# A change to a kernel

A Trainium2 kernel in raw Bass. Each change is traced through the code before it is run; then its result is given, and at the end why.

## The inputs

From the reference program:

~~~python
kernel_name = 'mk_decoder_preln_d2_seqx_r8_7bdd04'
~~~

The reference program's inputs, by name, type and shape:

~~~text
x: float32 [2, 512, 128]
ctx_1024: float32 [2, 154, 128]
L0_attn_w_qkv: float32 [3072, 128]
L0_attn_w_out: float32 [128, 1024]
L0_xattn_Wq: float32 [128, 128]
L0_xattn_bq: float32 [128]
L0_xattn_Wk: float32 [128, 128]
L0_xattn_bk: float32 [128]
L0_xattn_Wv: float32 [128, 128]
L0_xattn_bv: float32 [128]
L0_xattn_Wo: float32 [128, 128]
L0_xattn_bo: float32 [128]
L0_ffn_w_gate: float32 [352, 128]
L0_ffn_w_up: float32 [352, 128]
L0_ffn_w_down: float32 [128, 352]
L1_attn_Wq: float32 [6, 128, 128]
L1_attn_bq: float32 [6, 128]
L1_attn_Wk: float32 [6, 128, 128]
L1_attn_bk: float32 [6, 128]
L1_attn_Wv: float32 [6, 128, 128]
L1_attn_bv: float32 [6, 128]
L1_attn_Wo: float32 [6, 128, 128]
L1_attn_bo: float32 [6, 128]
L1_attn_omega: float32 [6, 8, 8]
L1_attn_g1: float32 [6, 128]
L1_attn_be1: float32 [6, 128]
L1_attn_W1: float32 [6, 128, 512]
L1_attn_bf1: float32 [6, 512]
L1_attn_W2: float32 [6, 512, 128]
L1_attn_bf2: float32 [6, 128]
L1_attn_g2: float32 [6, 128]
L1_attn_be2: float32 [6, 128]
L1_xattn_Wq: float32 [128, 128]
L1_xattn_bq: float32 [128]
L1_xattn_Wk: float32 [128, 128]
L1_xattn_bk: float32 [128]
L1_xattn_Wv: float32 [128, 128]
L1_xattn_bv: float32 [128]
L1_xattn_Wo: float32 [128, 128]
L1_xattn_bo: float32 [128]
L1_ffn_Wqkv: float32 [6, 128, 3072]
L1_ffn_q_scale: float32 [6, 64]
L1_ffn_k_scale: float32 [6, 64]
L1_ffn_Wo: float32 [6, 1024, 128]
L1_ffn_ln_g: float32 [6, 128]
L1_ffn_ln_b: float32 [6, 128]
L1_ffn_W1: float32 [6, 128, 682]
L1_ffn_b1: float32 [6, 682]
L1_ffn_W2: float32 [6, 341, 128]
L1_ffn_b2: float32 [6, 128]
~~~

## The kernel

This version passes the check below. Parts that the changes do not touch are left out, as marked.

~~~python
import math
from contextlib import ExitStack
import concourse.bass as bass
from concourse import mybir
F32 = mybir.dt.float32
BF16 = mybir.dt.bfloat16
I32 = mybir.dt.int32
ALU = mybir.AluOpType
ACT = mybir.ActivationFunctionType
AX = mybir.AxisListType.X
B, T, C = 2, 512, 128
N = B * T
# ... lines 13 to 15 left out
H, D = 16, 64
NP = H // 2
# ... lines 18 to 23 left out
HS, DS = 16, 8
DFF = 512
LAYERS = 6
# ... lines 27 to 34 left out
    def mark(self, key=None):
        self.n += 1
        if key is not None:
            assert key not in self.seen, key
            self.seen.add(key)
            self.book[key] = self.n
        return self.sem, 1
    def at(self, key):
        return self.sem, self.book.get(key, 1)
def build(nc, A, out, book):
    nc.disable_value_cache = True
    with ExitStack() as c:
        def sb(name, shape, dt=F32):
            return c.enter_context(nc.sbuf_tensor(name, shape, dt))
        def sg(name):
            return Signal(book, name, c.enter_context(nc.semaphore(name)))
# ... lines 51 to 78 left out
        full = [sg(f"full{k}") for k in range(8)]
        free = [sg(f"free{k}") for k in range(8)]
        taken = [Signal(book, f"taken{k}", None) for k in range(8)]
        dve_step, act_step = sg("dve_step"), sg("act_step")
        first_in, second_in, third_in, stored = raw("first_in"), raw("second_in"), raw("third_in"), raw("stored")
        centred, squared, rooted, normed = sg("centred"), sg("squared"), sg("rooted"), sg("normed")
        x_new = sg("x_new")
# ... lines 86 to 91 left out
        def step(eng, sgn, ins):
            ins.then_inc(*sgn.mark(("step", sgn.n)))
            eng.wait_ge(*sgn.at(("step", sgn.n - 1)))
# ... lines 95 to 97 left out
        def norm_mean_pe(pe, key, b, bank, src, wait=()):
# ... lines 99 to 106 left out
        def norm_pe(pe, key, b, bank, src, wait=()):
# ... lines 108 to 113 left out
        def norm_mul_dve(dve, key, b, out_=None):
            dve.wait_ge(*rooted.at((key, b)))
            dve.tensor_tensor(xn[:, b, :] if out_ is None else out_, xc[:, b, :], rs[:, b, :], ALU.mult).then_inc(*normed.mark((key, b)))
        def norm_dve(dve, key, b, bank, src, out_=None):
# ... lines 118 to 123 left out
        def norm_root_act(act, key, b, bank, eps, scale=1.0):
            act.wait_ge(*full[bank].at((key, b, "var")))
            step(act, act_step, act.activation(rs[:, b, :], ps[:, bank, :], ACT.Ln, bias=eps5[:, eps:eps + 1], scale=scale))
            act.sem_inc(free[bank].mark()[0], 1)
            act.activation(rs[:, b, :], rs[:, b, :], ACT.Exp, scale=-0.5).then_inc(*rooted.mark((key, b)))
        def norm_act(act, key, b, bank, eps, scale=1.0):
            norm_sq_act(act, key, b, bank)
            norm_root_act(act, key, b, bank, eps, scale)
# ... lines 132 to 138 left out
        tab0 = ar(4, T)
        late_use = ar(4 * T + 2 * T)
        tab = late_use[:, 0:4 * T].rearrange("p (a b) -> p a b", a=4)
# ... lines 142 to 153 left out
        scl = ar(2)
# ... lines 155 to 166 left out
        high_out, rest_out, mid_out, parts_out = sg("high_out"), sg("rest_out"), sg("mid_out"), sg("parts_out")
        KW = 64 + WIN
        q_sq, k_sq, v_ready = sg("q_sq"), sg("k_sq"), sg("v_ready")
        q_part, k_part, roped, k_added = sg("q_part"), sg("k_part"), sg("roped"), sg("k_added")
        guarded, n_ready = sg("guarded"), sg("n_ready")
        q_norm, k_norm, k_raised, k_first = sg("q_norm"), sg("k_norm"), sg("k_raised"), sg("k_first")
        topped, subbed, exped, added, inverted = sg("topped"), sg("subbed"), sg("exped"), sg("added"), sg("inverted")
        scaled, turned, merged = sg("scaled"), sg("turned"), sg("merged")
        v2_in, zeroed = [raw(f"v2_in{hf}") for hf in range(2)], sg("zeroed")
        shifted = sg("shifted")
# ... lines 177 to 194 left out
        def src_of(key, b):
            return xn[:, b, :] if key == "A" else xsh[:, b, :]
# ... lines 197 to 207 left out
        def a_qk_pe(pe, key, b, p):
# ... lines 209 to 218 left out
            else:
                pe.wait_ge(*k_part.at((key, b, p - 2, 1)))
# ... lines 221 to 226 left out
        def a_proj_pe(pe, key, b, l2, hooks):
# ... lines 228 to 235 left out
            if l2:
                a_v_pe(pe, key, b, 3)
                if "up" in hooks:
                    hooks["up"]()
                a_ss_pe(pe, key, b, NP // 2 - 1)
                a_v_pe(pe, key, b, 4)
                if "down" in hooks:
                    hooks["down"]()
# ... lines 244 to 344 left out
        def a_steps_pe(pe, key, b, l2, late):
            for p in range(NP):
# ... lines 347 to 356 left out
                if p in late:
                    late[p]()
# ... lines 359 to 381 left out
        def attn_pe(pe, units, l2, hooks=lambda key, b: ({}, {})):
            a_head_pe(pe, *units[0], l2)
            for n, (key, b) in enumerate(units):
                early, late = hooks(key, b)
                a_proj_pe(pe, key, b, l2, early)
                a_steps_pe(pe, key, b, l2, late)
                a_tail_pe(pe, key, b, l2, units[n + 1] if n + 1 < len(units) else None)
        def a_v_act(act, key, b, i):
            hf, t, kv = i // NT, i % NT, V_BANK[i]
            act.wait_ge(*full[kv].at((key, b, "v", i)))
            act.activation(V[:, t, 512 * hf:512 * hf + 512], ps[:, kv, :], ACT.Copy).then_inc(*v_ready.mark((key, b, i)))
# ... lines 393 to 407 left out
        def a_proj_act(act, key, b, l2, hooks):
# ... lines 409 to 415 left out
            if l2:
                a_v_act(act, key, b, 3)
                if "up" in hooks:
                    hooks["up"]()
# ... lines 420 to 422 left out
                step(act, act_step, act.activation(rn, rn, ACT.Ln, scale=2.0 ** 20, bias=eps5[:, 7:8]))
                act.activation(rn, rn, ACT.Exp, scale=-0.5, bias=eps5[:, 3:4]).then_inc(*n_ready.mark((key, b)))
                act.wait_ge(*n_ready.at((key, b)))
                act.activation(high, rn, ACT.Copy).then_inc(*high_out.mark((key, b)))
# ... lines 427 to 432 left out
        def a_mid_act(act, key, b):
            act.wait_ge(*rest_out.at((key, b)))
            act.activation(mid, rest, ACT.Copy).then_inc(*mid_out.mark((key, b)))
        def a_k_norm_act(act, key, b, p):
# ... lines 437 to 439 left out
            act.activation(knr[:, p % 2, :], ps[:, 2, :], ACT.Copy).then_inc(*k_norm.mark((key, b, p)))
            if p == NP - 1:
                read(act, 2, k_norm, (key, b, p))
        def a_exp_act(act, key, b, p, l2):
            for h in range(2):
                i = 2 * (p % 2) + h
                act.wait_ge(*subbed.at((key, b, p, h)))
                act.activation(blocks(P[:, i, :]), shft[:, i, :].rearrange("p (j k) -> p j k", j=4), ACT.Exp,
                               scale=8.0 if l2 else D ** -0.5).then_inc(*exped.mark((key, b, p, h)))
        def a_merge_act(act, key, b, p):
            act.wait_ge(*full[6].at((key, b, "o", p)))
            act.activation(ot(key, p), ps[:, 6, :], ACT.Copy).then_inc(*merged.mark((key, b, p)))
            if p == NP - 1:
                read(act, 6, merged, (key, b, p))
        def a_turn_act(act, key, b, p):
            for h in range(2):
                act.wait_ge(*full[4 + h].at((key, b, "t", p)))
                act.activation(PT[:, 2 * (p % 2) + h, :], ps[:, 4 + h, :], ACT.Copy).then_inc(*turned.mark((key, b, p, h)))
                if p == NP - 1:
                    read(act, 4 + h, turned, (key, b, p, h))
        def a_steps_act(act, key, b, l2, late):
            for p in range(NP):
# ... lines 462 to 464 left out
                    a_v_act(act, key, b, NT + 2 + p)
                if l2 and p + 2 < NP:
                    a_k_norm_act(act, key, b, p + 2)
                a_exp_act(act, key, b, p, l2)
                if p >= 2:
                    a_merge_act(act, key, b, p - 2)
                if p >= 1:
                    a_turn_act(act, key, b, p - 1)
                if p in late:
                    late[p]()
        def a_tail_act(act, key, b, l2, nxt):
            a_merge_act(act, key, b, NP - 2)
            if nxt and l2:
                a_square_act(act, *nxt, 0)
            a_turn_act(act, key, b, NP - 1)
            if nxt and l2:
                a_square_act(act, *nxt, 1)
            if nxt and v_with(l2, 1) is not None:
                a_v_act(act, *nxt, v_with(l2, 1))
            a_merge_act(act, key, b, NP - 1)
            if nxt and l2:
                a_square_act(act, *nxt, 2)
            if nxt and v_with(l2, 2) is not None:
                a_v_act(act, *nxt, v_with(l2, 2))
        def attn_act(act, units, l2, hooks=lambda key, b: ({}, {})):
            a_head_act(act, *units[0], l2)
            for n, (key, b) in enumerate(units):
                early, late = hooks(key, b)
                a_proj_act(act, key, b, l2, early)
                a_steps_act(act, key, b, l2, late)
                a_tail_act(act, key, b, l2, units[n + 1] if n + 1 < len(units) else None)
# ... lines 496 to 501 stand in the diff
                if l2:
                    dve.wait_ge(*squared_.at((key, b, p)))
                else:
                    dve.wait_ge(*full[k].at((key, b, "qk"[w], p)))
                dve.tensor_tensor(tmp[:, i, w, :], ps[:, k, :], tb[:, 2 * w, :], ALU.mult).then_inc(*part.mark((key, b, p, 0)))
                dve.tensor_tensor(sinp[:, i, T * w:T * w + T], ps[:, k, :], tb[:, 2 * w + 1, :], ALU.mult).then_inc(*part.mark((key, b, p, 1)))
                if p >= NP - 2:
                    read(dve, k, part, (key, b, p, 1))
        def a_proj_dve(dve, key, b, l2, hooks):
            for p in range(2, NP):
                a_rope_dve(dve, key, b, p, l2)
                if p in hooks:
                    hooks[p]()
        def a_q_norm_dve(dve, key, b, p):
            dve.wait_ge(*roped.at((key, b, p)))
            dve.wait_ge(*full[3].at((key, b, "spread", p)))
            dve.tensor_tensor(Q[:, p, :], Q[:, p, :], ps[:, 3, :], ALU.mult).then_inc(*q_norm.mark((key, b, p)))
            if p == NP - 1:
                read(dve, 3, q_norm, (key, b, p))
            if p < FIRST:
                dve.wait_ge(*k_added.at((key, b, p)))
                dve.wait_ge(*full[2].at((key, b, "spread", p)))
                dve.tensor_tensor(KT[:, p, :], KT[:, p, :], ps[:, 2, :], ALU.mult).then_inc(*k_first.mark((key, b, p)))
        def a_rest_dve(dve, key, b):
            dve.wait_ge(*high_out.at((key, b)))
            dve.scalar_tensor_tensor(rest, high, eps5[:, 8:9], rn, ALU.mult, ALU.add).then_inc(*rest_out.mark((key, b)))
        def a_parts_dve(dve, key, b):
            dve.wait_ge(*mid_out.at((key, b)))
            dve.wait_ge(*rest_out.at((key, b)))
            dve.scalar_tensor_tensor(three_parts, mid, eps5[:, 9:10], rest, ALU.mult, ALU.add).then_inc(*parts_out.mark((key, b)))
        def a_sum_dve(dve, key, b, p, l2):
            i, g = p % 3, 2 * (p % 2)
            if l2:
                dve.wait_ge(*exped.at((key, b, p, 1)))
                dve.tensor_reduce(nm[:, i, 8:16].rearrange("p (h j) -> p h j", h=2),
                                  P[:, g:g + 2, :].rearrange("p h (j k) -> p h j k", j=4)[:, :, :, 0:KW], AX, ALU.add).then_inc(*added.mark((key, b, p, 1)))
            else:
                for h in range(2):
                    dve.wait_ge(*exped.at((key, b, p, h)))
                    dve.tensor_reduce(nm[:, i, 8 + 4 * h:12 + 4 * h], blocks(P[:, g + h, :]), AX, ALU.add).then_inc(*added.mark((key, b, p, h)))
            dve.wait_ge(*added.at((key, b, p, 1)))
            dve.reciprocal(nm[:, i, 16:24], nm[:, i, 8:16]).then_inc(*inverted.mark((key, b, p)))
        def a_top_dve(dve, key, b, p):
            s4 = lambda h: ps[:, h, 0:4 * KW].rearrange("p (j k) -> p j k", j=4)
            i = p % 3
            for h in range(2):
                dve.wait_ge(*full[h].at((key, b, "s", p)))
                dve.tensor_reduce(nm[:, i, 4 * h:4 * h + 4], s4(h), AX, ALU.max).then_inc(*topped.mark((key, b, p, h)))
            for h in range(2):
                dve.wait_ge(*topped.at((key, b, p, h)))
                dve.tensor_tensor(shft[:, 2 * (p % 2) + h, :].rearrange("p (j k) -> p j k", j=4), s4(h),
                                  nm[:, i, 4 * h:4 * h + 4].unsqueeze(2).to_broadcast([128, 4, KW]), ALU.subtract)\
                    .then_inc(*subbed.mark((key, b, p, h)))
            if p == NP - 1:
                for h in range(2):
                    read(dve, h, subbed, (key, b, p, h))
        def attn_dve(dve, units, l2, hooks=lambda key, b: ({}, {})):
            for p in range(2):
                a_rope_dve(dve, *units[0], p, l2)
            for n, (key, b) in enumerate(units):
                early, late = hooks(key, b)
                a_proj_dve(dve, key, b, l2, early)
                if l2:
# ... lines 565 to 570 stand in the diff
                        a_q_norm_dve(dve, key, b, p + 1)
                    a_sum_dve(dve, key, b, p, l2)
                    if p in late:
                        late[p]()
                if n + 1 < len(units):
                    for p in range(2):
                        a_rope_dve(dve, *units[n + 1], p, l2)
                dve.wait_ge(*full[Y].at((key, b, "y")))
                dve.tensor_tensor(x[:, T * b:T * b + T], x[:, T * b:T * b + T], ps[:, Y, :], ALU.add)\
                    .then_inc(*x_new.mark((key, b)))
                read(dve, Y, x_new, (key, b))
                if NP + 2 in late:
                    late[NP + 2]()
        def a_k_raise_pool(pool, key, b, p):
            pool.wait_ge(*k_norm.at((key, b, p)))
            pool.wait_ge(*k_added.at((key, b, p)))
            pool.tensor_tensor(KT[:, p, :], KT[:, p, :], knr[:, p % 2, :], ALU.mult).then_inc(*k_raised.mark((key, b, p)))
        def attn_pool(pool, units, l2):
            for key, b in units:
                for p in range(NP):
                    i = slot(b, p)
                    swap_wait(pool, key, b, p)
                    pool.tensor_tensor(Q[:, p, :], tmp[:, i, 0, :], swp[:, i, 0:T], ALU.add).then_inc(*roped.mark((key, b, p)))
                    pool.tensor_tensor(KT[:, p, :], tmp[:, i, 1, :], swp[:, i, T:2 * T], ALU.add).then_inc(*k_added.mark((key, b, p)))
                if l2:
                    a_k_raise_pool(pool, key, b, 1)
                    a_k_raise_pool(pool, key, b, 2)
                for p in range(NP):
                    pool.wait_ge(*inverted.at((key, b, p)))
                    for h in range(2):
                        v = blocks(P[:, 2 * (p % 2) + h, :])
# ... lines 602 to 616 left out
        def attn_sp(sp, key, b, l2, loads=None):
            for p in range(NP):
                i = slot(b, p)
                sp.wait_ge(*k_part.at((key, b, p, 1)))
# ... lines 621 to 628 left out
        moved, fwo_in, fw_in = raw("moved"), raw("fwo_in"), raw("fw_in")
# ... lines 630 to 634 left out
        def src_ready(pe, key, b):
            if key == "A":
                pe.wait_ge(*normed.at(("A1", b)))
            else:
                pe.wait_ge(moved, B * key[1] + b + 1)
                pe.wait_ge(fw_in, 16 * (key[1] + 1))
        cols = lambda b: slice(T * b, T * b + T)
# ... lines 642 to 690 left out
        VR = a3(4, 32)
# ... lines 692 to 697 left out
        q_ready, k_ready, vv_ready = sg("q_ready"), sg("k_ready"), sg("vv_ready")
        picked, b_exp, b_prob, b_turn, b_ctx = sg("picked"), sg("b_exp"), sg("b_prob"), sg("b_turn"), sg("b_ctx")
        b_score, b_top, b_neg, b_inv = sg("b_score"), sg("b_top"), sg("b_neg"), sg("b_inv")
        b_normed = sg("b_normed")
        w_scaled, q4, q4_w, turned4, expg, hgate = sg("w_scaled"), sg("q4"), sg("q4_w"), sg("turned4"), sg("expg"), sg("hgate")
        h_gated, sil_step, pool_step = sg("h_gated"), sg("sil_step"), sg("pool_step")
        kb_ready, e_max, e_neg, e_exp, e_used = sg("kb_ready"), sg("e_max"), sg("e_neg"), sg("e_exp"), sg("e_used")
        e_inv, e_norm = sg("e_inv"), sg("e_norm")
# ... lines 706 to 717 left out
        def qkv_act(act, key, b, bias):
# ... lines 719 to 725 left out
            act.activation(VE.rearrange("p c (i w) -> p c i w", w=40)[:, :, :, 0:DS],
                           ps[:, 2, 0:128].rearrange("p (c i d) -> p c i d", c=4, i=4), ACT.Copy)
            for i in range(4):
                rows = slice(32 * i, 32 * i + 32)
                ins = act.activation(VR[rows, :, DS * i:DS * i + DS],
                                     ps[rows, 2, 128:256].rearrange("p (c w) -> p c w", c=4)[:, :, DS * i:DS * i + DS],
                                     ACT.Copy, scale=rem_in[rows, 0:1])
            ins.then_inc(*vv_ready.mark((key, b)))
# ... lines 734 to 738 left out
        def out_dve(dve, key, b, bias, bank=3):
            dve.wait_ge(*full[bank].at((key, b, "y")))
            dve.scalar_tensor_tensor(x[:, cols(b)], ps[:, bank, :], bias, x[:, cols(b)], ALU.add, ALU.add)\
                .then_inc(*x_new.mark((key, b)))
            read(dve, bank, x_new, (key, b))
# ... lines 744 to 785 left out
        def b_pe(pe):
            b_qkv_pe(pe, 0)
            b_score_pe(pe, 0)
            norm_pe(pe, "B1", 1, 7, x[:, cols(1)], (x_new.at(("A", 1)),))
# ... lines 790 to 792 left out
            for n in range(TILES + 1):
                if n == TILES - 1:
                    norm_mean_pe(pe, "C1", 0, 4, x[:, cols(0)], (x_new.at(("B", 0)),))
# ... lines 796 to 804 left out
        def b_qkv_act(act, b):
# ... lines 806 to 812 left out
            act.activation(vtB[0:SH, b, :, :], ps[0:SH, 6, 0:256].rearrange("p (a c) -> p a c", a=2), ACT.Copy).then_inc(*vv_ready.mark(("B", b)))
            read(act, 6, vv_ready, ("B", b))
        def b_score_act(act, b):
            for i, k in enumerate((4, 5)):
                act.wait_ge(*full[k].at(("B", b, "s", i)))
                n = NT * b + 2 * i
                act.activation(sc_[:, n:n + 2, :], ps[:, k, :].rearrange("p (j k) -> p j k", j=2)[:, :, 0:S], ACT.Copy).then_inc(*b_score.mark((b, i)))
                read(act, k, b_score, (b, i))
        def b_exp_act(act, n):
            act.wait_ge(*b_top.at(n))
            act.activation(m8[:, n, 32:33], m8[:, n, 0:1], ACT.Copy, scale=-C ** -0.5).then_inc(*b_neg.mark(n))
            act.wait_ge(*b_neg.at(n))
            act.activation(pe_[:, n, :], sc_[:, n, :], ACT.Exp, bias=m8[:, n, 32:33], scale=C ** -0.5)
            act.wait_ge(*picked.at(n))
            act.activation(pr_[:, n, :], rem[:, n, :], ACT.Exp, bias=m8[:, n, 32:33], scale=C ** -0.5).then_inc(*b_exp.mark(n))
        def b_turn_act(act, n):
            k = 6 + n % 2
            act.wait_ge(*full[k].at(("B", n, "t")))
            act.activation(pt2[0:SH, n % 2, :], ps[0:SH, k, 0:256], ACT.Copy).then_inc(*b_turn.mark(n))
            read(act, k, b_turn, n)
        def b_inv_act(act, b):
            act.wait_ge(*full[B_DEN[b]].at(("B", b, "o")))
            step(act, act_step, act.activation(rdB[:, b, :], ps[:, B_DEN[b], :], ACT.Ln, scale=128.0))
            act.sem_inc(free[B_DEN[b]].mark()[0], 1)
            act.activation(rdB[:, b, :], rdB[:, b, :], ACT.Exp, scale=-1.0).then_inc(*b_inv.mark(b))
# ... lines 838 to 861 left out
        def b_top_dve(dve, n):
            dve.wait_ge(*b_score.at((n // NT, n % NT // 2)))
            for r in range(TOPK // 8):
# ... lines 865 to 868 left out
                else:
                    step(dve, dve_step, dve.max(m, src))
                if r < TOPK // 8 - 1:
                    step(dve, dve_step, dve.match_replace(rem[:, n, :], m, src, -3e38))
# ... lines 873 to 879 left out
        def b_dve(dve):
            norm_sub_dve(dve, "B1", 1, 7, x[:, cols(1)])
# ... lines 882 to 889 left out
            norm_sub_dve(dve, "C1", 0, 4, x[:, cols(0)])
# ... lines 891 to 901 left out
        def fp4_scale(dve, src, nb, sb_):
            sca, inv = sb_[:, 0, 0:nb], sb_[:, 1, 0:nb]
            step(dve, dve_step, dve.tensor_reduce(inv, src, AX, ALU.max, apply_absolute_value=True))
            step(dve, dve_step, dve.tensor_scalar(sca, inv, 1 / 6, 1e-12, ALU.mult, ALU.max))
            step(dve, dve_step, dve.reciprocal(inv, sca))
            return dve.tensor_scalar(inv, inv, 1.0 - 2.0 ** -23, None, ALU.mult)
        def fp4_round(eng, sgn, src, nb, sb_, va, vu, dst):
            n = nb * FB
            a_, u_ = va[:, 0:n], vu[:, 0:n]
            step(eng, sgn, eng.tensor_tensor(blocks_of(va, n), src, wide(sb_[:, 1, :], nb), ALU.mult))
            step(eng, sgn, eng.tensor_scalar(u_.bitcast(I32), a_.bitcast(I32), EXPONENT, None, ALU.bitwise_and))
            step(eng, sgn, eng.tensor_scalar(u_, u_, 1.0, ROUND, ALU.max, ALU.mult))
            step(eng, sgn, eng.tensor_tensor(a_, a_, u_, ALU.add))
            step(eng, sgn, eng.tensor_tensor(a_, a_, u_, ALU.subtract))
            return eng.tensor_tensor(dst, blocks_of(va, n), wide(sb_[:, 0, :], nb), ALU.mult)
        Wv = lambda: blocks_of(wa, 70 * FB)
        def w_scale_dve(dve):
            dve.wait_ge(third_in, 16 * THIRD)
            step(dve, dve_step, fp4_scale(dve, Cw, 70, wb))
        def w_spread_dve(dve):
            step(dve, dve_step, dve.tensor_tensor(Wv(), Cw, wide(wb[:, 1, :], 70), ALU.mult))
        def w_unit_dve(dve):
            step(dve, dve_step, dve.tensor_scalar(wu.bitcast(I32), wa.bitcast(I32), EXPONENT, None, ALU.bitwise_and))
            step(dve, dve_step, dve.tensor_scalar(wu, wu, 1.0, ROUND, ALU.max, ALU.mult))
        def w_add_dve(dve):
            step(dve, dve_step, dve.tensor_tensor(wa, wa, wu, ALU.add))
        def w_subtract_dve(dve):
            step(dve, dve_step, dve.tensor_tensor(wa, wa, wu, ALU.subtract))
# ... lines 930 to 944 left out
        def c_w_act(act):
            for j, dst in enumerate((gT, uT)):
                act.wait_ge(*full[j].at(("C", "w", j)))
                act.activation(dst, ps[:, j, 0:I0], ACT.Copy).then_inc(*turned4.mark(("w", j)))
                read(act, j, turned4, ("w", j))
            act.wait_ge(*full[2].at(("C", "w", 2)))
            step(act, act_step, act.activation(dT[:, 0:2, :], ps[:, 2, 0:256].rearrange("p (a b) -> p a b", a=2), ACT.Copy))
            act.activation(dT[0:96, 2, :], ps[0:96, 2, 256:384], ACT.Copy).then_inc(*turned4.mark(("w", 2)))
# ... lines 953 to 959 left out
        def c_pe(pe):
            c_xn_pe(pe, 0)
            norm_pe(pe, "C1", 1, 7, x[:, cols(1)], (x_new.at(("B", 1)),))
# ... lines 963 to 993 left out
        def c_silu_act(act, b, half):
# ... lines 995 to 1001 left out
            step(act, sil_step, act.activation(e_, gate, ACT.Exp, scale=-1.0))
            step(act, sil_step, act.activation(e_, e_, ACT.Ln, bias=1.0))
            act.activation(e_, e_, ACT.Exp, scale=-1.0).then_inc(*expg.mark((b, half)))
        def c_act(act):
            norm_act(act, "C1", 1, 7, 0)
            for b in range(B):
                act.wait_ge(*full[2].at(("C", b, "xt")))
                act.activation(xqT[:, b, :], ps[:, 2, :], ACT.Copy).then_inc(*turned4.mark(("x", b)))
# ... lines 1010 to 1012 left out
            for b in range(B):
                for t in range(NT):
                    k = t % 2
                    act.wait_ge(*full[k].at(("C", b, "h", t)))
                    step(act, act_step, act.activation(hT[:, 0:2, 128 * t:128 * t + 128],
                                                       ps[:, k, 0:256].rearrange("p (a b) -> p a b", a=2), ACT.Copy))
                    act.activation(hT[0:96, 2, 128 * t:128 * t + 128], ps[0:96, k, 256:384], ACT.Copy).then_inc(*turned4.mark(("h", b, t)))
                    read(act, k, turned4, ("h", b, t))
        def c_x_dve(dve, b):
            src = ps[:, b, :].rearrange("p (a b) -> p a b", b=FB)
            dve.wait_ge(*full[b].at(("C", b, "x")))
            step(dve, dve_step, fp4_scale(dve, src, 32, qb))
# ... lines 1025 to 1027 left out
        def c_h_dve(dve, b):
            for half in range(2):
# ... lines 1030 to 1032 left out
                gate, up = (ps[:, 4:6, 0:I0], ps[:, 6:8, 0:I0]) if half == 0 else (ps[:, 0:2, 0:I0], ps[:, 2:4, 0:I0])
# ... lines 1034 to 1040 left out
                dve.tensor_tensor(h_, h_, up, ALU.mult).then_inc(*hgate.mark((b, half)))
# ... lines 1042 to 1044 left out
        def c_hq_dve(dve, b):
            v = blocks_of(hq[:, b, :], NT * I0)
            step(dve, dve_step, fp4_scale(dve, v, NT * I0 // FB, qb))
            fp4_round(dve, dve_step, v, NT * I0 // FB, qb, qa, qu, v).then_inc(*q4.mark(("h", b)))
            dve.wait_ge(*q4.at(("h", b)))
        def c_out_dve(dve, b):
            dve.wait_ge(*full[3].at(("C", b, "y")))
            dve.tensor_tensor(x[:, cols(b)], x[:, cols(b)], ps[:, 3, :], ALU.add).then_inc(*x_new.mark(("C", b)))
            read(dve, 3, x_new, ("C", b))
        def c_dve(dve):
            norm_sub_dve(dve, "C1", 1, 7, x[:, cols(1)])
# ... lines 1056 to 1120 left out
        def e_pe(pe, before):
            for b in range(B):
                norm_pe(pe, "E1", b, b, x[:, cols(b)], wait=(x_new.at((before, b)),))
# ... lines 1124 to 1135 left out
        def e_act(act):
            for b in range(B):
                norm_act(act, "E1", b, b, 0)
            for b in range(B):
                qkv_act(act, "E", b, Eb)
                act.wait_ge(*full[0].at(("E", b, "max")))
                act.activation(mT, ps[:, 0, :], ACT.Copy, scale=-1.0).then_inc(*e_neg.mark(b))
                read(act, 0, e_neg, b)
                for i in range(5):
# ... lines 1145 to 1148 left out
                    for c_ in range(4):
                        k = e_bank(i, c_)
                        act.wait_ge(*full[k].at(("E", b, "s", i, c_)))
                        act.activation(PT_[:, 4 * (i % 2) + c_, :], ps[:, k, :], ACT.Exp, scale=DS ** -0.5).then_inc(*e_exp.mark((b, i, c_)))
# ... lines 1153 to 1155 left out
        def e_dve(dve):
            dve.wait_ge(*x_new.at(("D", 1)))
            step(dve, dve_step, dve.memset(mx, 0.0))
            dve.memset(VE, 0.0)
            dve.memset(VR, 0.0).then_inc(*vv_one.mark("zero"))
            for b in range(B):
                norm_dve(dve, "E1", b, b, x[:, cols(b)])
# ... lines 1163 to 1181 left out
        vv_one = sg("vv_one")
# ... lines 1183 to 1212 left out
        om_ready, d_q, d_k, d_v, d_sq = sg("om_ready"), sg("d_q"), sg("d_k"), sg("d_v"), sg("d_sq")
        phi, ktok, own_only, state, masked, d_norm = sg("phi"), sg("ktok"), sg("own_only"), sg("state"), sg("masked"), sg("d_norm")
        summed, den_copied = sg("summed"), sg("den_copied")
        affine, relued = sg("affine"), sg("relued")
        wo_centred, w2_centred, bias_centred, d_inverted = sg("wo_centred"), sg("w2_centred"), sg("bias_centred"), sg("d_inverted")
# ... lines 1218 to 1221 left out
        HALVES = B * LAYERS
# ... lines 1223 to 1237 left out
        def d_qk_pe(pe, l, b):
            pe.wait_ge(qkv_in, (l + 1) * QKV_DMA)
            o_wait(pe, l, b)
            for j in range(2):
                scored(pe, l, b, j)
                pe.matmul(ps[:, j, :], Dw[:, j, :], o[:, cols(b)], start=True, stop=True).then_inc(*full[j].mark(("D", l, b, "qk", j)))
# ... lines 1244 to 1333 left out
        def d_out_pe(pe, l, c_):
            if B * l + c_ >= 1:
                pe.wait_ge(*rooted.at(("D2", *before(l, c_))))
            pe.matmul(ps[:, 4, :], centre_m[:, :], o[:, cols(c_)], start=True, stop=False)
# ... lines 1338 to 1407 left out
        def d_pe(pe):
            for b in range(B):
                norm_pe(pe, "D0", b, b, x[:, cols(b)], wait=(x_new.at(("C", b)),))
# ... lines 1411 to 1433 left out
        def d_den_act(act, l, b):
# ... lines 1435 to 1437 left out
            act.activation(recd[:, b, :], recd[:, b, :], ACT.Exp, scale=-1.0).then_inc(*d_inverted.mark((l, b)))
# ... lines 1439 to 1441 left out
        def d_rsqrt_act(act, key, l, c_, bank):
            act.wait_ge(*full[bank].at((key, l, c_, "var")))
            step(act, act_step, act.activation(rs[:, c_, :], ps[:, bank, :], ACT.Ln, bias=eps5[:, 0:1]))
            act.activation(rs[:, c_, :], rs[:, c_, :], ACT.Exp, scale=-0.5).then_inc(*rooted.mark((key, l, c_)))
        def d_h1_act(act, l, c_):
            ff_wait(act, l)
            act.wait_ge(*normed.at(("D1", l, c_)))
            act.activation(h1[:, c_, :], xn[:, c_, :], ACT.Identity, bias=Db[:, l % 2, 2:3], scale=Db[:, l % 2, 1:2]).then_inc(*affine.mark((l, c_)))
        def d_o_act(act, l, c_):
            act.wait_ge(*normed.at(("D2", l, c_)))
            act.activation(o[:, cols(c_)], xn[:, c_, :], ACT.Identity, bias=Db[:, l % 2, 4:5], scale=Db[:, l % 2, 3:4]).then_inc(o_ready, 1)
# ... lines 1453 to 1500 left out
        def d_sum_dve(dve, l, b, g):
            dve.wait_ge(*phi.at((l, b, 1, g)))
            dve.wait_ge(*full[6 + g].at(("D", l, b, "kt", g)))
            step(dve, dve_step, dve.tensor_tensor_scan(dsq[:, b, g, :], Kz[:, b, 2 * g, :], Kz[:, b, 2 * g + 1, :], 0.0, ALU.add, ALU.add))
            ins = dve.tensor_tensor(dsq[:, b, g, :], dsq[:, b, g, :], Qf[:, b, g, :], ALU.mult)
            if g == 1:
                ins.then_inc(*summed.mark((l, b)))
# ... lines 1508 to 1532 left out
        def d_wo_dve(dve, l):
# ... lines 1534 to 1536 left out
            step(dve, dve_step, dve.tensor_reduce(Dmean[:, 0:4], W2l, AX, ALU.add))
            step(dve, dve_step, dve.tensor_scalar(Dmean, Dmean, 1.0 / C, None, ALU.mult))
# ... lines 1539 to 1544 left out
        def d_om_dve(dve, l):
# ... lines 1546 to 1548 left out
            step(dve, dve_step, dve.tensor_scalar(Dqk[:, 2:4], Dqk[:, 0:2], DS ** -0.25, None, ALU.mult))
# ... lines 1550 to 1554 left out
        def d_dve_half(dve, h):
# ... lines 1556 to 1582 left out
            if hd:
                d_mask_dve(dve, *hd, 3)
                if hd[1] == 1 and hd[0] + 1 < LAYERS:
                    d_om_dve(dve, hd[0] + 1)
        def d_dve(dve):
            step(dve, dve_step, dve.memset(Vz, 0.0))
            step(dve, dve_step, dve.memset(den_eps, 1e-6))
            for b in range(B):
                norm_dve(dve, "D0", b, b, x[:, cols(b)], out_=o[:, cols(b)])
# ... lines 1592 to 1596 left out
                d_dve_half(dve, h)
            for b in range(B):
                o_wait(dve, LAYERS, b)
                dve.tensor_tensor(x[:, cols(b)], x[:, cols(b)], o[:, cols(b)], ALU.add).then_inc(*x_new.mark(("D", b)))
            for k in range(8):
                dve.sem_inc(free[k].mark()[0], 1)
        def qkv_weights(sp, l):
            rows = slice(128 * l, 128 * l + 128)
            for dst, src in ((Dw.rearrange("p a b -> p (a b)"), A["D_w"][rows, 0:3 * C]), (Dqk[:, 0:2], A["D_qk"][rows, :]), (omr, A["D_om"][rows, :]),
                             (bv, A["D_bv"][rows, :])):
                sp.dma_start(dst, src).then_inc(qkv_in, 16)
        def ff_weights_d(sp, l):
            rows, i = slice(128 * l, 128 * l + 128), l % 2
            for dst, src in ((DWo[:, i, :], A["D_w"][rows, 3 * C:4 * C]), (Db[:, i, :], A["D_b"][rows, :]), (DW1[:, i, :], A["D_w1"][rows, :]),
                             (DW2[:, 4 * i:4 * i + 4, :].rearrange("p a b -> p (a b)"), A["D_w2"][rows, :])):
                sp.dma_start(dst, src).then_inc(ff_in[i], 16)
        def d_sp(sp):
            sp.wait_ge(*x_new.at(("C", 1)))
            qkv_weights(sp, 0)
            sp.dma_start(OmS, A["OmS"]).then_inc(d_const, 16)
            sp.dma_start(Bn, A["Bn"]).then_inc(d_const, 16)
            sp.dma_start(own, A["own"]).then_inc(d_const, 16)
            sp.dma_start(centre_m, A["centre_m"]).then_inc(d_const, 16)
            ff_weights_d(sp, 0)
            ff_weights_d(sp, 1)
            for l in range(LAYERS - 1):
                sp.wait_ge(*d_v.at((l, 1)))
                sp.wait_ge(*om_ready.at(l))
                qkv_weights(sp, l + 1)
                if 0 < l:
                    sp.wait_ge(o_ready, B * l + B)
                    ff_weights_d(sp, l + 1)
        gg, f_mul = sg("gg"), sg("f_mul")
        f_const, scl_in, ff_in_ = raw("f_const"), raw("scl_in"), raw("ff_in_")
        tab_made = sg("tab_made")
        F_FF = 5 * 16
        xsh = sb("xsh", [128, B, T])
        aside = fix[:, 0:N].rearrange("p (b t) -> p b t", b=B)
        fsq, frs, fxn = xc[:, 0, :], rs[:, 0, :], xc[:, 1, :]
        fg = (fix[:, N:N + T], fsq)
        centre_f = fix[:, N + T:N + T + 128]
        fh = fix[:, N + T + 128:N + 4 * T + 128].rearrange("p (i t) -> p i t", i=3)
        def f_ff_wait(eng, l):
            eng.wait_ge(ff_in_, F_FF * (l + 1))
        def f_centre_pe(pe, l, b):
            pe.wait_ge(*shifted.at((l, b)))
            take(pe, 6)
            pe.matmul(ps[:, 6, :], centre_f, xsh[:, b, :], start=True, stop=True).then_inc(*full[6].mark(("F1", l, b, "xc")))
        def f_var_pe(pe, l, b):
            pe.wait_ge(*squared.at(("F1", l, b)))
            take(pe, 7)
            pe.matmul(ps[:, 7, :], mean_m[:, :], fsq, start=True, stop=True).then_inc(*full[7].mark(("F1", l, b, "var")))
        def f_up_pe(pe, l, b, i):
            c0, m = DIC[i]
            if i == 0:
                f_ff_wait(pe, l)
                pe.wait_ge(*affine.at(("F", l, b)))
            take(pe, 6)
            pe.matmul(ps[0:m, 6, :], W1[:, DI + c0:DI + c0 + m], fxn, start=True, stop=True).then_inc(*full[6].mark(("F", l, b, "gate", i)))
            take(pe, 7)
            pe.matmul(ps[0:m, 7, :], W1[:, c0:c0 + m], fxn, start=True, stop=True).then_inc(*full[7].mark(("F", l, b, "up", i)))
        def f_down_pe(pe, l, b):
            take(pe, Y)
            for i, (c0, m) in enumerate(DIC):
                pe.wait_ge(*f_mul.at((l, b, i)))
                last = pe.matmul(ps[:, Y, :], W2[0:m, i, :], fh[0:m, i, :], start=i == 0, stop=i == 2)
            last.then_inc(*full[Y].mark(("F", l, b, "f2")))
        def f_before(l, b):
            return (l, b - 1) if b else (l - 1, B - 1) if l else None
        def f_pe_hooks(pe, key, b):
# ... lines 1667 to 1669 left out
            return ({3: lambda: f_centre_pe(pe, *u), 4: lambda: f_var_pe(pe, *u), 6: lambda: f_up_pe(pe, *u, 0), 7: lambda: f_up_pe(pe, *u, 1),
                     "up": lambda: f_up_pe(pe, *u, 2), "down": lambda: f_down_pe(pe, *u)}, {})
        F_UNITS = [(("F", l), b) for l in range(LAYERS) for b in range(B)]
        def f_pe(pe):
            for b in range(B):
                norm_pe(pe, "F0", b, b, x[:, cols(b)], wait=(x_new.at(("E", b)),))
            pe.wait_ge(f_const, 80)
            attn_pe(pe, F_UNITS, True, lambda key, b: f_pe_hooks(pe, key, b))
            u = (LAYERS - 1, B - 1)
            f_centre_pe(pe, *u)
            f_var_pe(pe, *u)
            for i in range(3):
                f_up_pe(pe, *u, i)
            f_down_pe(pe, *u)
        def f_square_act(act, l, b):
            act.wait_ge(*full[6].at(("F1", l, b, "xc")))
            act.activation(fsq, ps[:, 6, :], ACT.Square).then_inc(*squared.mark(("F1", l, b)))
        def f_root_act(act, l, b):
            act.wait_ge(*full[7].at(("F1", l, b, "var")))
            act.activation(frs, ps[:, 7, :], ACT.Ln, bias=eps5[:, 0:1]).then_inc(*f_log.mark((l, b)))
            read(act, 7, f_log, (l, b))
            act.activation(frs, frs, ACT.Exp, scale=-0.5).then_inc(*rooted.mark(("F1", l, b)))
        f_log = sg("f_log")
        def f_xn_act(act, l, b):
            f_ff_wait(act, l)
            act.wait_ge(*normed.at(("F1", l, b)))
            act.activation(fxn, fxn, ACT.Identity, bias=lng[:, 1:2], scale=lng[:, 0:1]).then_inc(*affine.mark(("F", l, b)))
        def f_gelu_act(act, l, b, i):
            m = DIC[i][1]
            act.wait_ge(*full[6].at(("F", l, b, "gate", i)))
            if i == 2:
                act.wait_ge(*f_mul.at((l, b, 0)))
            act.activation(fg[i % 2][0:m, :], ps[0:m, 6, :], ACT.Gelu, bias=b1[0:m, 3 + i:4 + i]).then_inc(*gg.mark((l, b, i)))
# ... lines 1703 to 1717 stand in the diff
            f_exp_table(act)
            attn_act(act, F_UNITS, True, lambda key, b: f_act_hooks(act, key, b))
            u = (LAYERS - 1, B - 1)
            f_square_act(act, *u)
            f_root_act(act, *u)
            f_xn_act(act, *u)
            for i in range(3):
                f_gelu_act(act, *u, i)
        def shift_dve(dve, b, done):
            step(dve, dve_step, dve.tensor_copy(xsh[0:64, b, :], x[0:64, cols(b)]))
            dve.tensor_copy(xsh[64:128, b, 1:T], x[64:128, T * b:T * b + T - 1]).then_inc(*done)
        def f_shift_dve(dve, l, b):
            dve.wait_ge(*x_new.at((("F", l), b)))
            shift_dve(dve, b, shifted.mark((l, b)))
        def f_scale_dve(dve, l, b):
            dve.wait_ge(*rooted.at(("F1", l, b)))
            dve.tensor_tensor(fxn, ps[:, 6, :], frs, ALU.mult).then_inc(*normed.mark(("F1", l, b)))
            read(dve, 6, normed, ("F1", l, b))
        def f_mul_dve(dve, l, b, i):
            m = DIC[i][1]
            dve.wait_ge(*full[7].at(("F", l, b, "up", i)))
            dve.wait_ge(*gg.at((l, b, i)))
            dve.scalar_tensor_tensor(fh[0:m, i, :], ps[0:m, 7, :], b1[0:m, i:i + 1], fg[i % 2][0:m, :], ALU.add, ALU.mult).then_inc(*f_mul.mark((l, b, i)))
            read(dve, 7, f_mul, (l, b, i))
        def f_add_dve(dve, l, b):
            dve.wait_ge(*full[Y].at(("F", l, b, "f2")))
            dve.scalar_tensor_tensor(x[:, cols(b)], ps[:, Y, :], lng[:, 2:3], x[:, cols(b)], ALU.add, ALU.add).then_inc(*x_new.mark(("Ff", l, b)))
            read(dve, Y, x_new, ("Ff", l, b))
        def f_tab_dve(dve, l):
# ... lines 1747 to 1754 stand in the diff
            early, late = {}, {}
# ... lines 1756 to 1769 stand in the diff
            step(dve, dve_step, dve.memset(xsh[:, :, :], 0.0))
            step(dve, dve_step, dve.memset(P, 0.0))
            step(dve, dve_step, dve.memset(V2, 0.0))
            for b in range(B):
                norm_dve(dve, "F0", b, b, x[:, cols(b)])
                dve.tensor_copy(aside[:, b, :], x[:, cols(b)]).then_inc(*x_new.mark(("aside", b)))
                dve.wait_ge(*x_new.at(("aside", b)))
                dve.wait_ge(*normed.at(("F0", b)))
                dve.tensor_copy(x[:, cols(b)], xn[:, b, :]).then_inc(*x_new.mark(("F0", b)))
                dve.wait_ge(*x_new.at(("F0", b)))
            for b in range(B):
                shift_dve(dve, b, (moved, 1))
            dve.wait_ge(f_const, 80)
            f_tab_dve(dve, 0)
            attn_dve(dve, F_UNITS, True, lambda key, b: f_dve_hooks(dve, key, b))
            u = (LAYERS - 1, B - 1)
            f_scale_dve(dve, *u)
            for i in range(3):
                f_mul_dve(dve, *u, i)
            f_add_dve(dve, *u)
            dve.wait_ge(*x_new.at(("Ff", *u)))
            for b in range(B):
                dve.tensor_tensor(x[:, cols(b)], x[:, cols(b)], aside[:, b, :], ALU.add).then_inc(*x_new.mark(("F_end", b)))
        def f_pool(pool):
            attn_pool(pool, F_UNITS, True)
        def of_layer(name, l):
            return A[name][128 * l:128 * l + 128, :]
        def f_w_sp(sp, l):
            sp.dma_start(Wqkv.rearrange("p a b -> p (a b)"), of_layer("F_w", l)).then_inc(fw_in, 16)
            sp.dma_start(scl, of_layer("F_scl", l)).then_inc(scl_in, 16)
        def f_wo_sp(sp, l):
            sp.dma_start(Wo.rearrange("p a b -> p (a b)"), of_layer("F_wo", l)).then_inc(fwo_in, 16)
        def f_ff_sp(sp, l):
            for dst, name in ((W1, "F_w1"), (W2.rearrange("p a b -> p (a b)"), "F_w2"), (b1, "F_b1"), (lng[:, 0:2], "F_ln"), (lng[:, 2:3], "F_b2")):
                sp.dma_start(dst, of_layer(name, l)).then_inc(ff_in_, 16)
        def f_wo_next_sp(sp, l):
            sp.wait_ge(*x_new.at((("F", l - 1), B - 1)))
            f_wo_sp(sp, l)
        def f_sp(sp):
            sp.wait_ge(*x_new.at(("E", 1)))
            for dst, name in ((tab0, "tabF"), (ssel, "ssel"), (spr, "spr"), (sprb, "sprb"), (centre_f, "centre_m")):
                sp.dma_start(dst, A[name]).then_inc(f_const, 16)
            f_w_sp(sp, 0)
            f_wo_sp(sp, 0)
            f_ff_sp(sp, 0)
            for l in range(LAYERS):
                attn_sp(sp, ("F", l), 0, True, (lambda: f_wo_next_sp(sp, l)) if l > 0 else None)
                if l > 0:
                    sp.wait_ge(*x_new.at(("Ff", l - 1, B - 1)))
# ... lines 1819 to 1825 stand in the diff
        first = ((x[:, :], "x"), (mean_m[:, :], "mean_m"), (eps5[:, :], "eps5"))
        second = ((ident[:, :], "ident"), (identb[:, :], "identb"), (band[:, :, :], "band"), (bandw[:, :], "bandw"), (tab0, "tab0"), (Wqkv, "A_w"))
        third = ((Wo, "A_wo"), (ctxT, "ctx"), (Bw, "B_w"), (Bb, "B_b"), (Ew, "E_w"), (Eb, "E_b"), (hmask, "hmask"), (rem_in, "rem_in"), (ones_m, "ones_m"), (ones_r, "ones_r"), (sel, "sel"), (Cw, "C_w"), (tri, "tri"))
        assert len(third) == THIRD
        @block.sync
        def _(sp):
            for parts, sem in ((first, first_in), (second, second_in), (third, third_in)):
                for dst, name in parts:
                    sp.dma_start(dst, A[name]).then_inc(sem, 16)
            sp.wait_ge(*zeroed.at("A"))
            for b in range(B):
                attn_sp(sp, "A", b, False)
            d_sp(sp)
            f_sp(sp)
            sp.wait_ge(*x_new.at(("F_end", 1)))
            sp.dma_start(out, x[:, :]).then_inc(stored, 16)
            sp.wait_ge(stored, 16)
        @block.tensor
        def _(pe):
            pe.wait_ge(first_in, 16 * len(first))
            for b in range(B):
                norm_pe(pe, "A1", b, b, x[:, cols(b)])
            pe.wait_ge(second_in, 16 * len(second))
            attn_pe(pe, A_UNITS, False, lambda key, b: ({}, {} if b == 0 else {
                1: lambda: norm_mean_pe(pe, "B1", 0, 3, x[:, cols(0)], (x_new.at(("A", 0)),)), 3: lambda: norm_var_pe(pe, "B1", 0, 3)}))
            b_pe(pe)
            c_pe(pe)
            d_pe(pe)
            e_pe(pe, "D")
            f_pe(pe)
        @block.scalar
        def _(act):
# ... lines 1858 to 1872 left out
        def _(dve):
            dve.wait_ge(first_in, 16 * len(first))
            for b in range(B):
                norm_dve(dve, "A1", b, b, x[:, cols(b)])
            dve.wait_ge(second_in, 16 * len(second))
            attn_dve(dve, A_UNITS, False, lambda key, b: ({}, {5: lambda: w_scale_dve(dve), 7: lambda: w_spread_dve(dve)} if b == 0 else {
                0: lambda: w_unit_dve(dve), 1: lambda: w_add_dve(dve), 2: lambda: norm_sub_dve(dve, "B1", 0, 3, x[:, cols(0)]),
# ... lines 1880 to 1900 left out
def more(a, f, np):
# ... lines 1902 to 1913 left out
    for j, n in enumerate(("gate", "up")):
# ... lines 1915 to 1923 left out
    L = LAYERS
# ... lines 1925 to 1955 left out
def kernel(**inp):
# ... lines 1957 to 1987 left out
    a["tab0"] = np.stack([cos2, sin2, cos2, sin2], 1).astype(np.float32)
# ... lines 1989 to 2008 left out
~~~

## The check

Each version is built for the chip and then run in the instruction-level simulator with its race detector on. The run must end, and the outputs must be finite and agree with the reference within bounds. A version can fail by a data race, a semaphore race, a deadlock, NaN or inf, wrong values, a read of memory that it has not written, or a refusal by the build. The simulator fills memory that was never written with NaN and refuses most reads of bytes that still belong to an earlier tile.

## Change 1, to the kernel above

~~~diff
--- before.py
+++ after.py
@@ -496,6 +496,8 @@
         def a_rope_dve(dve, key, b, p, l2):
             tb = tab if l2 else tab0
             i, n = slot(b, p), NP * b + p - 3
+            if l2 and n == -3:
+                dve.wait_ge(*tab_made.at((key[1], 1)))
             if n >= 0:
                 dve.wait_ge(*k_added.at((key, n // NP, n % NP)))
             for w, (k, part, squared_) in enumerate(((p % 2, q_part, q_sq), (2 + p % 2, k_part, k_sq))):
@@ -565,6 +567,8 @@
                     a_rest_dve(dve, key, b)
                     a_q_norm_dve(dve, key, b, 0)
                     a_parts_dve(dve, key, b)
+                if "down" in early:
+                    early["down"]()
                 for p in range(NP):
                     a_top_dve(dve, key, b, p)
                     if l2 and p + 1 < NP:
@@ -1703,15 +1707,28 @@
             read(act, 6, gg, (l, b, i))
         def f_exp_table(act):
             act.preload_act_table_set("natural_log_exp_and_others")
+        def f_move_act(act, l, b):
+            act.wait_ge(*x_new.at(("Ff", l, b)))
+            step(act, act_step, act.activation(xsh[0:64, b, :], x[0:64, cols(b)], ACT.Copy))
+            act.activation(xsh[64:128, b, 1:T], x[64:128, T * b:T * b + T - 1], ACT.Copy).then_inc(moved, 1)
+        def f_tab_act(act, l, i):
+            act.wait_ge(scl_in, 16 * (l + 1))
+            act.wait_ge(*k_part.at((("F", l - 1), B - 1, NP - 1, 1)))
+            for j in (2 * i, 2 * i + 1):
+                ins = act.activation(tab[:, j, :], tab0[:, j, :], ACT.Copy, scale=scl[:, i:i + 1])
+            ins.then_inc(*tab_made.mark((l, i)))
         def f_act_hooks(act, key, b):
             u = f_before(key[1], b)
             if u is None:
                 return {}, {}
+            l, late = key[1], {3: lambda: f_move_act(act, *u)}
+            if b == B - 1 and l + 1 < LAYERS:
+                late[4], late[5] = lambda: f_tab_act(act, l + 1, 0), lambda: f_tab_act(act, l + 1, 1)
             def last():
                 f_gelu_act(act, *u, 2)
                 f_exp_table(act)
             return ({3: lambda: f_square_act(act, *u), 4: lambda: f_root_act(act, *u), 5: lambda: f_xn_act(act, *u), 6: lambda: f_gelu_act(act, *u, 0),
-                     7: lambda: f_gelu_act(act, *u, 1), "up": last}, {})
+                     7: lambda: f_gelu_act(act, *u, 1), "up": last}, late)
         def f_act(act):
             for b in range(B):
                 norm_act(act, "F0", b, b, 0)
@@ -1747,8 +1764,8 @@
             dve.wait_ge(scl_in, 16 * (l + 1))
             for j in range(4):
                 ins = dve.tensor_scalar(tab[:, j, :], tab0[:, j, :], scl[:, j // 2:j // 2 + 1], None, ALU.mult)
-            ins.then_inc(*tab_made.mark(l))
-            dve.wait_ge(*tab_made.at(l))
+            ins.then_inc(*tab_made.mark((l, 1)))
+            dve.wait_ge(*tab_made.at((l, 1)))
         def f_dve_hooks(dve, key, b):
             l = key[1]
             u = f_before(l, b)
@@ -1756,14 +1773,9 @@
             def multiply():
                 f_mul_dve(dve, *u, 1)
                 f_mul_dve(dve, *u, 2)
-            def move():
-                dve.wait_ge(*x_new.at(("Ff", *u)))
-                shift_dve(dve, u[1], (moved, 1))
             if u is not None:
-                early = {4: lambda: f_scale_dve(dve, *u), 6: lambda: f_mul_dve(dve, *u, 0), 7: multiply}
-                late[1], late[3] = lambda: f_add_dve(dve, *u), move
-            if b == B - 1 and l + 1 < LAYERS:
-                late[5] = lambda: f_tab_dve(dve, l + 1)
+                early = {4: lambda: f_scale_dve(dve, *u), 6: lambda: f_mul_dve(dve, *u, 0), 7: multiply,
+                         "down": lambda: f_add_dve(dve, *u)}
             late[NP + 2] = lambda: f_shift_dve(dve, l, b)
             return early, late
         def f_dve(dve):
@@ -1819,7 +1831,7 @@
                     f_ff_sp(sp, l)
                 attn_sp(sp, ("F", l), 1, True)
                 if l + 1 < LAYERS:
-                    sp.wait_ge(*tab_made.at(l))
+                    sp.wait_ge(*tab_made.at((l, 1)))
                     f_w_sp(sp, l + 1)
         A_UNITS = [("A", b) for b in range(B)]
         block = c.enter_context(nc.Block())
~~~

### Trace

**Step 1. The hunks.**
- `a_rope_dve`: with `l2` and `n == -3` (b = 0, p = 0), DVE now waits `tab_made.at((key[1], 1))`.
- `attn_dve`: `early["down"]()` is called after `a_parts_dve`, before the p loop.
- `f_move_act` is new: ACT copies x to `xsh` in two pieces and increments `moved`.
- `f_tab_act` is new: ACT writes `tab[:, 2i:2i+2, :]` from `tab0` and `scl`, and marks `tab_made` with `(l, i)`.
- `f_act_hooks`: late hooks 3, 4 and 5 on ACT.
- `f_tab_dve`: its key changes from `l` to `(l, 1)`; the engine stays DVE.
- `f_dve_hooks`: `move` and the late table are removed; `f_add_dve` goes from late 1 to "down".
- `f_sp`: the wait uses the new key `(l, 1)`.

**Step 2. The rope wait.** `n = NP * b + p - 3` equals -3 only for b = 0, p = 0, so there is one wait per F layer. For layer 0 the key is (0, 1), marked by `f_tab_dve(dve, 0)`. For l = 1 to 5 the keys are (l, 1), marked by `f_tab_act(act, l, 1)` in unit (l-1, 1), late 5. DVE reaches that wait after its own p loop of unit (l-1, 1). Every key has a writer. The number behind each key is taken up in step 7.

**Step 3. `f_add_dve` moved earlier.** It waits `full[Y].at(("F", l, b, "f2"))`. PE issues that in the "down" hook, after `a_v_pe(pe, key, b, 4)`, and needs `f_mul` 0, 1 and 2. DVE issued these in early 6 and 7, inside `a_proj_dve`, before the new call. The gelu 2 they need is in ACT's "up" hook, ahead of the reciprocal-root work that DVE's `a_rest_dve` already awaits. Does PE's "down" need a later DVE result? Nothing printed before "down" needs a later DVE instruction. The tail of `a_proj_pe` is left out. No cycle is visible here.

**Step 4. Does removing `move` lose a DVE wait on x?** `dve.wait_ge(*x_new.at(("Ff", *u)))` is gone. The next DVE reader of x in those columns is the attention add one layer later. The order runs through others: ACT waits `("Ff", l, b)`, increments `moved`, PE's `src_ready` waits `moved`, and DVE waits `full[Y]` of that attention. For the last unit the wait `x_new.at(("Ff", *u))` stays in `f_dve`. The data dependence is still ordered.

**Step 5. `f_move_act`.** Initial DVE shifts give `moved` = 2. Unit (0,1) moves (0,0) and gives 3; unit (1,0) moves (0,1) and gives 4. `src_ready` wants `B * key[1] + b + 1`: (1,0) wants 3, (1,1) wants 4, and (5,1) wants 12, which is 2 plus the 10 moves. `moved` is a raw semaphore with absolute numbers, so two engines incrementing it in an ordered sequence leaves the counts right. The old readers of `xsh[:, b, :]`, such as `f_centre_pe`, finished before "f2", hence before the awaited `x_new`. The first copy is waited on through `step`, so `moved` covers both. Column 0 of partitions 64 to 127 keeps its memset zero. Copies from SBUF to SBUF on ACT are legal operands.

**Step 6. `f_tab_act` data.** For l = 1 it waits `scl_in` 32 and `k_part.at((("F", 0), 1, 7, 1))`, the last rope read of `tab` in layer 0. Rows 0 and 1 are read by the q products, which precede that k product on DVE's queue, which the Trainium skill's PSUM page calls strict FIFO. `scl` is a per-partition scale, the form `qkv_act` uses with `rem_in`. SP loads `scl` for l + 1 after awaiting `tab_made` for (l, 1). The buffers are ordered, provided the semaphore numbers are right.

**Step 7. What number does `tab_made.at((0, 1))` hold?** `mark` does `self.n += 1` and `self.book[key] = self.n`, so the number is the rank of the mark in the order in which Python traces the code. It is not the rank in run time. `at` returns `self.book.get(key, 1)`, which points to a filled book on the pass that counts.

Before the change only DVE marked `tab_made`, in its own program order. Now there are two engines: ACT marks (1,0), (1,1), ..., (5,0), (5,1), and DVE marks (0,1).

The bodies in the printed block come in the order `@block.sync`, `@block.tensor`, `@block.scalar`, and then `def _(dve)`. If each body is traced where it stands, ACT's ten marks come first: (1,0) = 1, (1,1) = 2, (2,1) = 4, (3,1) = 6, (4,1) = 8, (5,1) = 10. DVE's (0,1) then gets 11.

Do other signals share this pattern safely? `x_new` is marked on DVE throughout the printed lines and `rooted` on ACT. `free` is marked by several engines but without a key. `tab_made` is the one keyed signal here with two marking engines whose run order is the reverse of the body order.

**Step 8. Running it.** In `f_dve`, `f_tab_dve(dve, 0)` issues its four products. The last increments `tab_made` from 0 to 1. The next line, `dve.wait_ge(*tab_made.at((0, 1)))`, waits for 11.

Only ACT can supply ten more. Its first, `f_tab_act(act, 1, 0)`, stands in unit (0, 1), late 4, and waits `k_part.at((("F", 0), 1, 7, 1))`. DVE produces that in `a_rope_dve`, inside `attn_dve`, which follows the blocked wait. ACT even stops earlier, at its first wait on a product of layer 0's rope. PE waits for the same ropes, and SP's `attn_sp` waits `k_part`. Nothing can move.

**Step 9. Could the book come out otherwise?** If DVE's body were traced before ACT's, (0,1) would be 1 and (1,1) would be 3, and all waits would hold. The printed source places the scalar body first. The block's handling of bodies and the lines that build the book are left out, so this is the only doubt.

With the printed order the numbers for ACT's keys would also be one too low: (1,1) = 2 would be met by DVE's mark plus (1,0). That early release would matter only after the hang.

**Step 10. Weighing.** Steps 2 to 6 close on data flow and on the `moved` counts. Step 8 is certain on every schedule, given the printed body order: DVE waits for 11 increments while ten of them depend on DVE going on. It is met at the start of section F, before any weakened wait could cause a race. The forecast is that the run stops in a deadlock.

Verdict before the run: it deadlocks (chance of passing: 8 in 100).

### Result

The version deadlocked.

~~~text
DeadlockException: Deadlock detected!
simulate(): machine quiescent with 42 timeline(s) still parked — deadlock:
  core 0 I-13964: parked on SemWait { wait: SyncWait { sync_type: semaphore, id: 100, ant_name: Some("full0"), wait_mode: sem_ge_imm, wait_value: Some(127), wait_reg: None }, receive_overhead_ns: 8 }
  core 0 I-18308: parked on SemWait { wait: SyncWait { sync_type: semaphore, id: 221, ant_name: Some("tab_made"), wait_mode: sem_ge_imm, wait_value: Some(11), wait_reg: None }, receive_overhead_ns: 11 }
  core 0 I-21165: parked on SemWait { wait: SyncWait { sync_type: semaphore, id: 156, ant_name: Some("swapped0"), wait_mode: sem_ge_imm, wait_value: Some(224), wait_reg: None }, receive_overhead_ns: 35 }
[cut]
~~~

## Trying a fix

Steps 7 and 8 found it: the message parks a wait on `tab_made` for 11, the number they derived for key (0, 1). A repair must number DVE's mark before ACT's ten. As with `moved`, `raw` with absolute counts does so: layer l is ready at 2l + 1.

~~~diff
--- before.py
+++ after.py
@@ -498,5 +498,5 @@
             i, n = slot(b, p), NP * b + p - 3
             if l2 and n == -3:
-                dve.wait_ge(*tab_made.at((key[1], 1)))
+                dve.wait_ge(tab_made, 2 * key[1] + 1)
             if n >= 0:
                 dve.wait_ge(*k_added.at((key, n // NP, n % NP)))
@@ -1633,5 +1633,5 @@
         gg, f_mul = sg("gg"), sg("f_mul")
         f_const, scl_in, ff_in_ = raw("f_const"), raw("scl_in"), raw("ff_in_")
-        tab_made = sg("tab_made")
+        tab_made = raw("tab_made")
         F_FF = 5 * 16
         xsh = sb("xsh", [128, B, T])
@@ -1717,5 +1717,5 @@
             for j in (2 * i, 2 * i + 1):
                 ins = act.activation(tab[:, j, :], tab0[:, j, :], ACT.Copy, scale=scl[:, i:i + 1])
-            ins.then_inc(*tab_made.mark((l, i)))
+            ins.then_inc(tab_made, 1)
         def f_act_hooks(act, key, b):
             u = f_before(key[1], b)
@@ -1765,6 +1765,6 @@
             for j in range(4):
                 ins = dve.tensor_scalar(tab[:, j, :], tab0[:, j, :], scl[:, j // 2:j // 2 + 1], None, ALU.mult)
-            ins.then_inc(*tab_made.mark((l, 1)))
-            dve.wait_ge(*tab_made.at((l, 1)))
+            ins.then_inc(tab_made, 1)
+            dve.wait_ge(tab_made, 1)
         def f_dve_hooks(dve, key, b):
             l = key[1]
@@ -1832,5 +1832,5 @@
                 attn_sp(sp, ("F", l), 1, True)
                 if l + 1 < LAYERS:
-                    sp.wait_ge(*tab_made.at((l, 1)))
+                    sp.wait_ge(tab_made, 2 * l + 1)
                     f_w_sp(sp, l + 1)
         A_UNITS = [("A", b) for b in range(B)]
~~~

DVE's mark gives 1, and ACT's pair for layer l gives 2l and 2l + 1, so every wait counts exactly the writes it needs. ACT's next increment follows `k_part`, which follows DVE's earlier mark and rope wait, so no uncounted increment races. No semaphore is added. The remaining risk is a hazard that the deadlock hid in the moved `f_add_dve` or `f_move_act`, or a left-out use of `tab_made`; the printed lines show neither. Chance of passing: 85 in 100.

The patched version passed the check.

The passing run confirms that `tab_made` now counts in run order. ACT's tables, the moved `f_add_dve` and `f_move_act` all stay, so the patch cures the fault and adds no order beyond what the change intended. Numbering DVE's mark first is one repair and not, as the text before the run has it, a must: a separate signal for layer 0's table would also take DVE's mark out of ACT's count. What goes is the key bookkeeping: `2 * l + 1` is right only while layer 0 marks once and each later layer marks twice. The six edits passed together, none was tested alone, and the patched version was not run on a chip.

## Why change 1 failed

The rule comes from the code: there is one counter per `Signal`, and `self.book[key] = self.n` is an absolute rank in tracing order. A wait on such a rank is right when the marks complete in that order. Out of that order it may pass on another key's mark or, as here, ask for marks that can only follow it. In the passing kernel DVE alone marked `tab_made`, so rank and run order agreed.

A chip would hang as well, since the waits are in the program; the Trainium skill's page on hangs lists unsatisfiable semaphore waits as a cause.

The trace in hindsight. Steps 7 and 8 decided it, and what they rest the forecast on holds. One aside in step 8 is doubtful, that ACT stops at a wait on a product of layer 0's rope: the message lists a parked wait on `full0`, the signal of a bank that PE fills, and it is likely ACT's, held up by the rope only through PE. Step 7's view of other keyed signals covers printed lines only.

Step 3 left the tail of `a_proj_pe` open; the patched version keeps the "down" hook and passes, which settles that doubt for the simulator. Step 9's doubt about body order is settled by the value in the message. The early release it names, a wait for 2 on (1, 1) where 3 marks are needed, was never reached; in the patched version that wait asks for 3, so the fault is absent.

To carry over. When a change lets a second engine mark a semaphore whose wait values are ranks taken while the code is traced, number the marks in tracing order and compare that with the run-time order before trusting any wait.
